# A change to a kernel

A Trainium2 kernel in Tile for eight cores. Each change is traced through the code before it is run; then its result is given, and at the end why.

## The reference

~~~python
import numpy as np
import jax
import jax.numpy as jnp
def _softmax(x, axis=-1):
    return jax.nn.softmax(x, axis=axis)
def _gelu(x):
    return jax.nn.gelu(x, approximate=True)
def _silu(x):
    return jax.nn.silu(x)
def _sigmoid(x):
    return jax.nn.sigmoid(x)
def _layernorm(x, axis=-1, eps=1e-05):
    m = jnp.mean(x, axis=axis, keepdims=True)
    v = jnp.var(x, axis=axis, keepdims=True)
    return (x - m) / jnp.sqrt(v + eps)
def _scatter_add(tgt, idx, src, axis=0):
    return tgt.at[idx].add(src)
def _segment_sum(src, seg, n):
    return jax.ops.segment_sum(src, seg, n)
kernel_name = 'mk_xattn_ffn_d1_seqx_r8_fc8fdf'
def setup_float32(seed: int=0):
    np.random.seed(seed)
    _w = jnp.asarray
    def _rec_inputs():
        import jax
        import jax.numpy as jnp
        _rk = jax.random.key(0)
        x = 7.22e-05 + 1 * jax.random.normal(jax.random.fold_in(_rk, 1), (16, 64, 256), jnp.float32)
        _lenS = 64 - jax.random.randint(jax.random.fold_in(_rk, 7), (16,), 0, max(1, 64 // 4) + 1, jnp.int32)
        _lenS2 = 64 - jax.random.randint(jax.random.fold_in(_rk, 8), (16,), 0, max(1, 64 // 4) + 1, jnp.int32)
        _ctx_2048P = jax.random.normal(jax.random.fold_in(_rk, 11), (16, 16, 256), jnp.float32)
        _ctx_2048c = jax.random.dirichlet(jax.random.fold_in(_rk, 511), 0.3 * jnp.ones((16,), jnp.float32), (16, 64))
        _ctx_2048t = jnp.einsum('bsk,bkd->bsd', _ctx_2048c, _ctx_2048P)
        _ctx_2048t = _ctx_2048t * jax.lax.rsqrt(jnp.mean(jnp.square(_ctx_2048t)) + 1e-12) * 0.953939
        ctx_2048 = 4.13588e-05 + 0.999923 * (_ctx_2048t + 0.3 * jax.random.normal(jax.random.fold_in(_rk, 611), (16, 64, 256), jnp.float32))
        return (x, ctx_2048)
    x, ctx_2048 = _rec_inputs()
    def _L0_xattn_setup():
        import jax, jax.numpy as jnp
        import numpy as np
        N, E, T, H = (8, 64, 256, 8)
        key = jax.random.key(0)
        ks = jax.random.split(key, 6)
        s = 1.0 / np.sqrt(E)
        return {'mask': jax.random.normal(ks[0], (N, E, T), jnp.float32), 'encodings': jax.random.normal(ks[1], (N, E, T), jnp.float32), 'w_in': jax.random.normal(ks[2], (3 * E, E), jnp.float32) * s, 'b_in': jnp.zeros((3 * E,), jnp.float32), 'w_out': jax.random.normal(ks[3], (E, E), jnp.float32) * s, 'b_out': jnp.zeros((E,), jnp.float32), 'w_ct': jax.random.normal(ks[4], (E, E), jnp.float32) * s, 'b_ct': jnp.zeros((E,), jnp.float32), 'local_size': 64}
    _L0_xattn_all = _L0_xattn_setup()
    _L0_xattn_in = {k: v for k, v in _L0_xattn_all.items() if k in ('w_in', 'b_in', 'w_out', 'b_out', 'w_ct', 'b_ct')}
    del _L0_xattn_all
    def _L0_ffn_setup():
        import jax, jax.numpy as jnp
        import numpy as np
        B, S, DIM = (2, 256, 256)
        INTER = 128
        E = 8
        K = 2
        N_SHARED = 1
        ROUTE_SCALE = 1.0
        key = jax.random.key(0)
        ks = jax.random.split(key, 8)
        s_in = 1.0 / np.sqrt(DIM)
        s_hid = 1.0 / np.sqrt(INTER)
        return {'x': jax.random.normal(ks[0], (B, S, DIM), dtype=jnp.float32), 'gate_w': jax.random.normal(ks[1], (E, DIM), dtype=jnp.float32) * s_in, 'w1': jax.random.normal(ks[2], (E, INTER, DIM), dtype=jnp.float32) * s_in, 'w2': jax.random.normal(ks[3], (E, DIM, INTER), dtype=jnp.float32) * s_hid, 'w3': jax.random.normal(ks[4], (E, INTER, DIM), dtype=jnp.float32) * s_in, 'ws1': jax.random.normal(ks[5], (N_SHARED * INTER, DIM), dtype=jnp.float32) * s_in, 'ws2': jax.random.normal(ks[6], (DIM, N_SHARED * INTER), dtype=jnp.float32) * s_hid, 'ws3': jax.random.normal(ks[7], (N_SHARED * INTER, DIM), dtype=jnp.float32) * s_in}
    _L0_ffn_all = _L0_ffn_setup()
    _L0_ffn_in = {k: v for k, v in _L0_ffn_all.items() if k in ('gate_w', 'w1', 'w2', 'w3', 'ws1', 'ws2', 'ws3')}
    del _L0_ffn_all
    return {'x': x, 'ctx_2048': ctx_2048, 'L0_xattn_w_in': _L0_xattn_in['w_in'], 'L0_xattn_b_in': _L0_xattn_in['b_in'], 'L0_xattn_w_out': _L0_xattn_in['w_out'], 'L0_xattn_b_out': _L0_xattn_in['b_out'], 'L0_xattn_w_ct': _L0_xattn_in['w_ct'], 'L0_xattn_b_ct': _L0_xattn_in['b_ct'], 'L0_ffn_gate_w': _L0_ffn_in['gate_w'], 'L0_ffn_w1': _L0_ffn_in['w1'], 'L0_ffn_w2': _L0_ffn_in['w2'], 'L0_ffn_w3': _L0_ffn_in['w3'], 'L0_ffn_ws1': _L0_ffn_in['ws1'], 'L0_ffn_ws2': _L0_ffn_in['ws2'], 'L0_ffn_ws3': _L0_ffn_in['ws3']}
def reference_float32(x, ctx_2048, L0_xattn_w_in, L0_xattn_b_in, L0_xattn_w_out, L0_xattn_b_out, L0_xattn_w_ct, L0_xattn_b_ct, L0_ffn_gate_w, L0_ffn_w1, L0_ffn_w2, L0_ffn_w3, L0_ffn_ws1, L0_ffn_ws2, L0_ffn_ws3):
    import jax
    import jax.numpy as jnp
    def _L0_xattn_ref(mask, encodings, w_in, b_in, w_out, b_out, w_ct, b_ct, local_size):
        import jax, jax.numpy as jnp
        import numpy as np
        N, E, T, H = (8, 64, 256, 8)
        n, e, t = mask.shape
        d = e // H
        x = jnp.transpose(mask, (0, 2, 1))
        qkv = x @ w_in.T + b_in
        q, k, v = jnp.split(qkv, 3, axis=-1)
        q = q.reshape(n, t, H, d)
        k = k.reshape(n, t, H, d)
        v = v.reshape(n, t, H, d)
        scores = jnp.einsum('bqhd,bkhd->bhqk', q, k) / jnp.sqrt(jnp.asarray(d, q.dtype))
        idx = jnp.arange(t)
        band = jnp.abs(idx[:, None] - idx[None, :]) <= local_size
        neg = jnp.asarray(jnp.finfo(scores.dtype).min, scores.dtype)
        scores = jnp.where(band[None, None], scores, neg)
        attn = jax.nn.softmax(scores, axis=-1)
        o = jnp.einsum('bhqk,bkhd->bqhd', attn, v).reshape(n, t, e)
        o = o @ w_out.T + b_out
        o = jnp.transpose(o, (0, 2, 1))
        y = jax.nn.relu(o) * encodings
        out = jnp.einsum('nit,io->not', y, w_ct) + b_ct[None, :, None]
        return out
    def _L0_ffn_ref(x, gate_w, w1, w2, w3, ws1, ws2, ws3):
        import jax, jax.numpy as jnp
        import numpy as np
        B, S, DIM = (2, 256, 256)
        INTER = 128
        E = 8
        K = 2
        N_SHARED = 1
        ROUTE_SCALE = 1.0
        shape = x.shape
        xf = x.reshape(-1, DIM)
        scores = jax.nn.softmax(xf @ gate_w.T, axis=-1)
        weights, idx = jax.lax.top_k(scores, K)
        weights = weights * ROUTE_SCALE
        h = jnp.einsum('td,eid->eti', xf, w1)
        g = jax.nn.silu(h) * jnp.einsum('td,eid->eti', xf, w3)
        eo = jnp.einsum('eti,edi->etd', g, w2)
        comb = jnp.einsum('tke,tk->te', jax.nn.one_hot(idx, E, dtype=xf.dtype), weights)
        y = jnp.einsum('etd,te->td', eo, comb)
        z = jax.nn.silu(xf @ ws1.T) * (xf @ ws3.T) @ ws2.T
        return (y + z).reshape(shape)
    x = x + _L0_xattn_ref(_layernorm(x, axis=-1), ctx_2048, L0_xattn_w_in, L0_xattn_b_in, L0_xattn_w_out, L0_xattn_b_out, L0_xattn_w_ct, L0_xattn_b_ct, 64)
    x = x + _L0_ffn_ref(_layernorm(x, axis=-1), L0_ffn_gate_w, L0_ffn_w1, L0_ffn_w2, L0_ffn_w3, L0_ffn_ws1, L0_ffn_ws2, L0_ffn_ws3)
    return x
_drawn_inputs = setup_float32
def setup_float32(seed=0):
    import zlib
    import numpy as np
    out = dict(_drawn_inputs(seed))
    spreads = {'L0_xattn_b_in': (0.0, 0.1), 'L0_xattn_b_out': (0.0, 0.1), 'L0_xattn_b_ct': (0.0, 0.1)}
    factors = {}
    for name, (base, spread) in spreads.items():
        noise = np.random.default_rng([zlib.crc32(name.encode()), seed]).standard_normal(out[name].shape)
        drawn = base * np.exp(spread * noise) if base else spread * noise
        out[name] = jnp.asarray(drawn.astype(out[name].dtype))
    for name, factor in factors.items():
        out[name] = (out[name] * factor).astype(out[name].dtype)
    return out
def setup_inputs():
    return {k: jnp.asarray(v).astype(jnp.bfloat16) for k, v in setup_float32(0).items()}
def reference(**inputs):
    out = reference_float32(**{k: v.astype(jnp.float32) for k, v in inputs.items()})
    return jax.tree.map(lambda v: v.astype(jnp.bfloat16), out)
~~~

## The kernel

This version passes the check below.

~~~python
from concourse import mybir
from concourse.libnrt import PhysicalAddress, get_dma_mask_from_physical, logical_to_physical_core_id
from concourse.masks import make_identity
F32 = mybir.dt.float32
BF16 = mybir.dt.bfloat16
U32 = mybir.dt.uint32
ALU = mybir.AluOpType
ACTF = mybir.ActivationFunctionType
AX = mybir.AxisListType
ET = mybir.EngineType
LIMIT = 64.0 / 8.0**0.5
def input_shard_spec():
    b = (("core_a", "core_b", "hbm"), None, None)
    return {"x": b, "ctx_2048": b}
def kernel(tc, ins, outs):
    nc = tc.nc
    ins = {k: v[tuple(slice(None) for _ in v.shape)] for k, v in ins.items()}
    out = outs[0][:, :, :]
    with (
        tc.sbuf_pool(name="sb", bufs=1) as sb,
        tc.psum_pool(name="ps", bufs=1) as ps,
        tc.manual_schedule(engines={ET.PE, ET.DVE, ET.Activation, ET.Pool, ET.SP}),
    ):
        _body(tc, nc, ins, out, sb, ps)
def _body(tc, nc, ins, out, sb, ps):
    x = ins["x"].rearrange("b e t -> (b e) t")
    ctx = ins["ctx_2048"].rearrange("b e t -> (b e) t")
    w_in, b_in = ins["L0_xattn_w_in"], ins["L0_xattn_b_in"]
    w_out, b_out = ins["L0_xattn_w_out"], ins["L0_xattn_b_out"]
    w_ct, b_ct = ins["L0_xattn_w_ct"], ins["L0_xattn_b_ct"]
    gate_w = ins["L0_ffn_gate_w"]
    w1, w2, w3 = ins["L0_ffn_w1"], ins["L0_ffn_w2"], ins["L0_ffn_w3"]
    ws1, ws2, ws3 = ins["L0_ffn_ws1"], ins["L0_ffn_ws2"], ins["L0_ffn_ws3"]
    V, S, G, T, Y = nc.vector, nc.scalar, nc.gpsimd, nc.tensor, nc.sync
    def st(shape, dt, name):
        return sb.tile(shape, dt, name=name, tag=name)
    def pS(name, dt=F32):
        return ps.tile([128, 2, 512 if dt == F32 else 1024], dt, name=name, tag="S", bufs=3)
    def pO(c, name, dt=F32):
        return ps.tile([128, 512 if dt == F32 else 1024], dt, name=name, tag=f"o{c}", bufs=1)
    x_sb = st([128, 256], BF16, "x_sb")
    wq = st([128, 2, 64], BF16, "wq")
    wv = st([128, 2, 64], BF16, "wv")
    brow = st([128, 2, 2, 64], BF16, "brow")
    bd4s = st([128, 544], BF16, "bd4s")
    bd4 = bd4s[:, 0:512].rearrange("p (j f) -> p j f", j=4)
    def diag(t, u):
        return t[:].rearrange("p (j f) -> p j f", f=136)[:, :, 64 * u : 64 * u + 64].rearrange(
            "p j (h r) -> p j h r", r=32)[:, :, :, 0:8]
    bd = st([128, 5, 128], BF16, "bd")
    bc = st([128, 3, 1], BF16, "bc")
    bv = bc[:, 2, :]
    gw = st([8, 256], BF16, "gw")
    ctx_sb = st([128, 256], BF16, "ctx_sb")
    w1T = st([128, 2, 1152], BF16, "w1T")
    w3T = st([128, 2, 1152], BF16, "w3T")
    w2T = st([128, 1, 2304], BF16, "w2T")
    S.preload_act_table_set("natural_log_exp_and_others")
    Y.dma_start(out=x_sb[:], in_=x)
    Y.dma_start(out=wq[:], in_=w_in[0:128, :].unsqueeze(1).to_broadcast([128, 2, 64]))
    ones = st([128, 256], BF16, "ones")
    V.memset(ones[:], 1.0)
    V.memset(bd4s[:], 0.0)
    V.memset(brow[:], 0.0)
    for d in range(2):
        Y.dma_start(out=bc[64 * d : 64 * d + 64, :, :], in_=b_in.rearrange("(a e o) -> e a o", a=3, o=1))
    ident = st([128, 128], BF16, "ident")
    make_identity(nc, ident[:])
    G.dma_start(out=wv[0:64, :, :], in_=w_in[128:192, :].unsqueeze(1).to_broadcast([64, 2, 64]))
    G.dma_start(out=wv[64:128, :, :], in_=w_out.unsqueeze(1).to_broadcast([64, 2, 64]))
    def brow_dma(a, src):
        Y.dma_start(out=brow[0:1, a, :, :], in_=src.rearrange("(o u e) -> o u e", o=1, u=1).to_broadcast([1, 2, 64]))
    V.memset(bd[:], 0.0)
    eps = st([128, 1], F32, "eps")
    V.memset(eps[:], 1e-5)
    brow_dma(0, b_out)
    Y.dma_start(out=gw[:], in_=gate_w)
    Y.dma_start(out=ctx_sb[:], in_=ctx)
    for d in range(2):
        Y.dma_start(out=bd[64 * d : 64 * d + 64, 4, 64 * d : 64 * d + 64], in_=w_ct)
    brow_dma(1, b_ct)
    Y.dma_start_transpose(out=w1T[:, :, 0:128], in_=ws1)
    Y.dma_start_transpose(out=w3T[:, :, 0:128], in_=ws3)
    Y.dma_start_transpose(out=w1T[:, :, 128:1152], in_=w1.rearrange("e i d -> (e i) d"))
    Y.dma_start_transpose(out=w3T[:, :, 128:1152], in_=w3.rearrange("e i d -> (e i) d"))
    Y.dma_start_transpose(out=w2T[:, :, 0:256], in_=ws2)
    Y.dma_start_transpose(out=w2T[:, :, 256:2304], in_=w2.rearrange("e d i -> (e d) i"))
    mside = st([128, 64], BF16, "mside")
    mmain = st([128, 128], BF16, "mmain")
    vp = st([128, 2, 4, 4, 32], BF16, "vp")
    vs = st([128, 2, 4, 4, 32], BF16, "vs")
    onesp = st([128, 4, 32], BF16, "onesp")
    oness = st([128, 2, 4, 32], BF16, "oness")
    jmask = st([128, 4], F32, "jmask")
    bqm = st([128, 4], F32, "bqm")
    V.tensor_reduce(out=jmask[:], in_=ident[:].rearrange("p (g j d) -> p j g d", g=4, j=4), axis=AX.XY, op=ALU.add)
    G.tensor_tensor(out=bqm[:], in0=jmask[:], in1=bc[:, 0, :].to_broadcast([128, 4]), op=ALU.mult)
    G.affine_select(out=mmain[:], in_=ones[:, 0:128], pattern=[[1, 128]], compare_op=ALU.is_ge,
                    fill=0.0, base=64, channel_multiplier=-1)
    G.affine_select(out=mmain[:], in_=mmain[:], pattern=[[-1, 128]], compare_op=ALU.is_ge,
                    fill=0.0, base=64, channel_multiplier=1)
    G.affine_select(out=mside[0:64, :], in_=ones[0:64, 0:64], pattern=[[1, 64]], compare_op=ALU.is_ge,
                    fill=0.0, base=0, channel_multiplier=-1)
    G.affine_select(out=mside[64:128, :], in_=ones[64:128, 0:64], pattern=[[-1, 64]], compare_op=ALU.is_ge,
                    fill=0.0, base=0, channel_multiplier=1)
    G.memset(vs[:], 0.0)
    parts = [[1, 2], [3, 4], [5, 6], [7]]
    every = [st([128, len(rs_), 256], BF16, f"every{n}") for n, rs_ in enumerate(parts)]
    for ev in every:
        G.memset(ev[:], 0.0)
    iota8 = st([128, 8], F32, "iota8")
    G.iota(iota8[:], pattern=[[1, 8]], base=0, channel_multiplier=0, allow_small_or_imprecise_dtypes=True)
    V.memset(onesp[:], 0.0)
    V.memset(oness[:], 0.0)
    for j in range(4):
        V.memset(onesp[:, j, 8 * j : 8 * j + 8], 1.0)
    for a in range(2):
        V.tensor_copy(out=oness[64 * a : 64 * a + 64, a], in_=onesp[64 * a : 64 * a + 64])
    stats1 = st([128, 6], F32, "stats1")
    mv1 = st([128, 2], F32, "mv1")
    stats2 = st([128, 2, 6], F32, "stats2")
    mv2 = st([128, 2], F32, "mv2")
    def ln_rstd(mv, n):
        lv = st([128, 1], F32, "lv" + n)
        rstd = st([128, 1], F32, "rstd" + n)
        S.activation(out=lv[:], in_=mv[:, 1:2], func=ACTF.Ln, bias=eps[:])
        S.activation(out=rstd[:], in_=lv[:], func=ACTF.Exp, scale=-0.5)
        return rstd
    def ln_apply(src, dst, mv, rstd):
        V.tensor_scalar(out=dst, in0=src, scalar1=mv[:, 0:1], scalar2=rstd[:], op0=ALU.subtract, op1=ALU.mult)
    dup = lambda t: t[:].rearrange("p a e -> p (a e)")
    warm = pS("warm")
    def dummy(o, k, start=True):
        n = o.shape[-1]
        for _ in range(k):
            T.matmul(o, ones[:, 0:128], ones[:, 0:n], start=start, stop=True, skip_group_check=True)
    tp = pO(1, "tp", BF16)
    dummy(warm[:, 0, 0:256], 10)
    tp2 = pO(0, "tp2", BF16)
    T.transpose(tp[:, 0:128], dup(wq), ident[:])
    dummy(warm[:, 0, 0:256], 4)
    V.bn_stats(out=stats1[:], in_=x_sb[:])
    V.bn_aggr(out=mv1[:], in_=stats1[:])
    tq = tp[:, 0:128].rearrange("p (a e) -> p a e", a=2)
    tq2 = tp2[:, 0:128].rearrange("p (a e) -> p a e", a=2)
    rstd1 = ln_rstd(mv1, "1")
    hb = [slice(0, 64), slice(64, 128)]
    for d in range(2):
        V.tensor_copy(out=bd[hb[d], 0:2, hb[d]], in_=tq[hb[d]])
    xn = st([128, 256], BF16, "xn")
    ln_apply(x_sb[:], xn[:], mv1, rstd1)
    for d in range(2):
        V.tensor_copy(out=diag(bd4s, d)[hb[d]], in_=tq[hb[d], 0, :].rearrange("p (h j d) -> p j h d", h=2, j=4))
    b2 = brow[:].rearrange("p a b e -> p a (b e)")
    kq = pO(1, "kq")
    qo = [pS(f"qx{j}")[:, 0, 0:256] for j in range(3)] + [kq[:, 256:512]]
    T.transpose(tp2[:, 0:128], dup(wv), ident[:])
    for d in range(2):
        S.copy(out=bd[hb[d], 2:4, hb[d]], in_=tq2[hb[d]])
    T.matmul(kq[:, 0:256], bd[:, 1, :], xn[:], start=True, stop=True)
    for j in range(3):
        T.matmul(qo[j], bd4[:, j, :], xn[:], start=True, stop=True)
    V.memset(vp[:], 0.0)
    kT = st([128, 256], BF16, "kT")
    qm = st([128, 4, 256], BF16, "qm")
    gwT = st([128, 2, 2, 8], BF16, "gwT")
    V.tensor_copy(out=kT[:], in_=kq[:, 0:256])
    T.matmul(qo[3], bd4[:, 3, :], xn[:], start=True, stop=True)
    def q_act(j):
        S.activation(out=qm[:, j, :], in_=qo[j], func=ACTF.Identity, bias=bqm[:, j : j + 1])
    def q_dve(j):
        V.tensor_scalar_add(out=qm[:, j, :], in0=qo[j], scalar1=bqm[:, j : j + 1])
    q_act(0)
    q_dve(1)
    q_act(2)
    q_dve(3)
    SC = 1.0 / (8.0 ** 0.5)
    lnD = st([128, 256], F32, "lnD")
    rD = st([128, 256], F32, "rD")
    on = st([128, 256], BF16, "on")
    yT = st([128, 256], BF16, "yT")
    x2 = st([128, 256], F32, "x2")
    nb = st([128, 1], F32, "nb")
    bcol = st([128, 1], F32, "bcol")
    bctx = st([128, 256], BF16, "bctx")
    x2p = {}
    def x2_0(c):
        cs = slice(128 * c, 128 * c + 128)
        T.matmul(x2p[c], b2[:, 1, :], ones[:, 0:128], start=True, stop=False, skip_group_check=True)
        T.matmul(x2p[c], ident[:], x_sb[:, cs], start=False, stop=False, skip_group_check=True)
        T.matmul(x2p[c], bd[:, 4, :], bctx[:, cs], start=False, stop=False, skip_group_check=True)
    def x2_1(c):
        cs = slice(128 * c, 128 * c + 128)
        T.matmul(x2p[c], bd[:, 4, :], yT[:, cs], start=False, stop=True, skip_group_check=True)
    babs = st([128, 1], F32, "babs")
    def attention(n):
        od = {}
        started = set()
        def od_of(c):
            if c not in od:
                od[c] = pO(c, f"od{c}{n}")
            return od[c][:, 0:256].rearrange("p (a q) -> p a q", a=2)
        def pv_mm(c, g, dst, lhs, rhs, qs, last):
            first = (c, g) not in started
            started.add((c, g))
            T.matmul(od_of(c)[32 * g : 32 * g + 32, dst, qs], lhs, rhs, start=first, stop=last, skip_group_check=True)
        def s_mm(out, r, j, ks, qs):
            T.matmul(out, kT[r, ks], qm[r, j, qs], start=True, stop=True)
        def s_main(c, jp):
            ss = [pS(f"s{c}{jp}{pr}{n}") for pr in range(2)]
            cs = slice(128 * c, 128 * c + 128)
            for jj in range(2):
                for g in range(4):
                    s_mm(ss[g // 2][:, g % 2, 128 * jj : 128 * jj + 128], slice(32 * g, 32 * g + 32), 2 * jp + jj, cs, cs)
            return ss
        def s_side():
            ss = [pS(f"ss{pr}{n}") for pr in range(2)]
            for j in range(4):
                for g in range(4):
                    r = slice(32 * g, 32 * g + 32)
                    o_ = ss[g // 2][:, g % 2, 64 * j : 64 * j + 64]
                    s_mm(o_[0:64], r, j, slice(128, 192), slice(64, 128))
                    s_mm(o_[64:128], r, j, slice(64, 128), slice(128, 192))
            return ss
        def e(ss, mask, w, nm_):
            pms = []
            for pr in range(2):
                src = ss[pr][:, :, 0:256]
                p0 = st([128, 2, 256], BF16, f"p0{nm_}{pr}")
                pm = st([128, 2, 256], BF16, f"pm{nm_}{pr}")
                S.activation(out=p0[:], in_=src, func=ACTF.Exp, scale=SC)
                V.tensor_tensor(out=pm[:].rearrange("p g (j f) -> p (g j) f", f=w),
                                in0=p0[:].rearrange("p g (j f) -> p (g j) f", f=w),
                                in1=mask[:].unsqueeze(1).to_broadcast([128, 512 // w, w]), op=ALU.mult)
                pms.append(pm)
            return pms
        def v_main(pms, c, jp):
            for jj in range(2):
                j = 2 * jp + jj
                for dst in (1, 0):
                    for g in range(4):
                        pv_mm(c, g, dst, vp[:, c, g, j, :] if dst == 0 else onesp[:, j, :],
                              pms[g // 2][:, g % 2, 128 * jj : 128 * jj + 128], slice(0, 128),
                              j == 3 and dst == 0)
        def v_side(pms, a):
                for j in range(4):
                    for dst in (1, 0):
                        for g in range(4):
                            pv_mm(a, g, dst, vs[:, a, g, j, :] if dst == 0 else oness[:, a, j, :],
                                  pms[g // 2][:, g % 2, 64 * j : 64 * j + 64], slice(64 - 64 * a, 128 - 64 * a),
                                  False)
        def norm_a(c):
            cs = slice(128 * c, 128 * c + 128)
            S.activation(out=lnD[:, cs], in_=od_of(c)[:, 1], func=ACTF.Ln)
            S.activation(out=rD[:, cs], in_=lnD[:, cs], func=ACTF.Exp, scale=-1.0)
        def norm_b(c):
            cs = slice(128 * c, 128 * c + 128)
            V.tensor_tensor(out=on[:, cs], in0=od_of(c)[:, 0], in1=rD[:, cs], op=ALU.mult)
        po = {}
        def proj_a(c):
            cs = slice(128 * c, 128 * c + 128)
            T.matmul(po[c][:, 0, 0:128], bd[:, 3, :], on[:, cs], start=True, stop=True)
        def proj_b(c):
            cs = slice(128 * c, 128 * c + 128)
            V.scalar_tensor_tensor(out=yT[:, cs], in0=po[c][:, 0, 0:128], scalar=nb[:], in1=ctx_sb[:, cs],
                                   op0=ALU.max, op1=ALU.mult)
        def proj_c(c):
            V.bn_stats(out=stats2[:, c, :], in_=x2p[c])
            S.copy(out=x2[:, 128 * c : 128 * c + 128], in_=x2p[c])
        qkmax = st([128, 2], F32, "qkmax")
        pv = pO(0, "pv")
        dummy(pv[:, 384:512], 4)
        s0 = s_main(0, 0)
        V.tensor_reduce(out=qkmax[:, 0:1], in_=kT[:], axis=AX.X, op=ALU.max, apply_absolute_value=True)
        for c in range(2):
            cs = slice(128 * c, 128 * c + 128)
            T.matmul(pv[:, cs], xn[:, cs], bd[:, 2, :], start=True, stop=True)
        T.matmul(pv[:, 256:257], bd[:, 3, :], bv, start=True, stop=False)
        T.matmul(pv[:, 256:257], b2[:, 0, :], ones[:, 0:1], start=False, stop=True)
        qu = pO(1, "qu")
        T.matmul(qu[:, 0:256], bd[:, 0, :], xn[:], start=True, stop=True)
        for c in range(2):
            T.matmul(qu[:, 256 + 8 * c : 264 + 8 * c], gw[:, 128 * c : 128 * c + 128], ident[0:8, 0:8],
                     start=True, stop=True)
        vpf = vp[:].rearrange("p c g j f -> p (c g) (j f)")
        vsrc = pv[:, 0:256].rearrange("p (cg j d) -> p cg j d", cg=8, j=4)
        for j in range(4):
            V.tensor_copy(out=vpf[:, :, 40 * j : 40 * j + 8], in_=vsrc[:, :, j, :])
        V.tensor_scalar_mul(out=nb[:], in0=pv[:, 256:257], scalar1=-1.0)
        G.tensor_copy(out=vs[0:64, 0], in_=vp[0:64, 1])
        G.tensor_copy(out=vs[64:128, 1], in_=vp[64:128, 0])
        G.tensor_scalar(out=bcol[:], in0=nb[:], scalar1=-1.0, scalar2=None, op0=ALU.mult)
        G.tensor_scalar(out=bctx[:], in0=ctx_sb[:], scalar1=bcol[:], scalar2=None, op0=ALU.mult)
        s1 = s_side()
        dummy(qu[:, 384:512], 9)
        p0 = e(s0, mmain, 128, "a")
        p1 = e(s1, mside, 64, "c")
        s2 = s_main(0, 1)
        od_of(0)
        v_main(p0, 0, 0)
        p2 = e(s2, mmain, 128, "b")
        s3 = s_main(1, 0)
        v_side(p1, 0)
        V.tensor_reduce(out=qkmax[:, 1:2], in_=qu[:, 0:256], axis=AX.X, op=ALU.max, apply_absolute_value=True)
        V.tensor_reduce(out=babs[:], in_=bc[:, 0, :], axis=AX.X, op=ALU.max, apply_absolute_value=True)
        gpv = qu[:, 256:272].rearrange("p (c e) -> p c e", c=2)
        V.tensor_copy(out=gwT[:, :, 0, :], in_=gpv)
        V.tensor_scalar_mul(out=gwT[:, :, 1, :], in0=gpv, scalar1=-0.5)
        p3 = e(s3, mmain, 128, "d")
        s4 = s_main(1, 1)
        v_main(p2, 0, 1)
        v_side(p1, 1)
        v_main(p3, 1, 0)
        po[0] = pS(f"po0{n}")
        po[1] = pS(f"po1{n}")
        x2p[0] = po[0][:, 1, 0:128]
        x2_0(0)
        wm = pS("wm")
        p4 = e(s4, mmain, 128, "e")
        norm_a(0)
        norm_b(0)
        v_main(p4, 1, 1)
        proj_a(0)
        norm_a(1)
        proj_b(0)
        x2p[1] = pO(0, "x2p1")[:, 0:128]
        x2_0(1)
        dummy(wm[:, 0, 0:128], 2)
        x2_1(0)
        norm_b(1)
        dummy(wm[:, 0, 0:128], 6)
        proj_a(1)
        proj_b(1)
        proj_c(0)
        dummy(wm[:, 0, 0:128], 6)
        x2_1(1)
        fallback(qkmax)
        proj_c(1)
    def fallback(qkmax):
        prod = st([128, 1], F32, "prod")
        pmax = st([1, 1], F32, "pmax")
        flag = st([1, 1], mybir.dt.int32, "flag")
        G.tensor_tensor(out=babs[:], in0=babs[:], in1=qkmax[:, 1:2], op=ALU.add)
        G.tensor_tensor(out=prod[:], in0=qkmax[:, 0:1], in1=babs[:], op=ALU.mult)
        G.tensor_reduce(out=pmax[:], in_=prod[:], axis=AX.C, op=ALU.max)
        G.tensor_scalar(out=flag[:], in0=pmax[:], scalar1=LIMIT, scalar2=None, op0=ALU.is_gt)
        def tail(ds, o):
            S.activation(out=lnD[:], in_=ds[:], func=ACTF.Ln)
            S.activation(out=rD[:], in_=lnD[:], func=ACTF.Exp, scale=-1.0)
            V.tensor_tensor(out=on[:], in0=o, in1=rD[:], op=ALU.mult)
            pt = pS("ptf")
            T.matmul(pt[:, 0, 0:256], bd[:, 3, :], on[:], start=True, stop=True)
            V.scalar_tensor_tensor(out=yT[:], in0=pt[:, 0, 0:256], scalar=nb[:], in1=ctx_sb[:], op0=ALU.max, op1=ALU.mult)
            main1, ptx = x2p[1], pS("ptx")
            for c in range(2):
                x2p[c] = ptx[:, c, 0:128]
                x2_0(c)
                x2_1(c)
            V.bn_stats(out=stats2[:, 0, :], in_=x2p[0])
            S.copy(out=x2[:, 0:128], in_=x2p[0])
            V.tensor_copy(out=main1, in_=x2p[1])
            x2p[1] = main1
        unsafe = nc.values_load(flag[0:1, 0:1], min_val=0, max_val=1)
        with tc.If(unsafe != 0):
            _row_max_fallback(nc, st, pS, pO, ident, ones, kT, qm, vp, tail)
    attention("")
    xn2 = st([128, 256], BF16, "xn2")
    V.bn_aggr(out=mv2[:], in_=stats2[:])
    rstd2 = ln_rstd(mv2, "2")
    S.preload_act_table_set("silu_and_others")
    wm = pS("wm2")
    xnT = [st([128, 128], BF16, f"xnT{c}") for c in range(2)]
    dummy(wm[:, 0, 0:128], 8)
    xtp = [pO(c, f"xtp{c}", BF16) for c in range(2)]
    for c in range(2):
        cs = slice(128 * c, 128 * c + 128)
        ln_apply(x2[:, cs], xn2[:, cs], mv2, rstd2)
        T.transpose(xtp[c][:, 0:128], xn2[:, cs], ident[:])
    for c in range(2):
        V.tensor_copy(out=xnT[c][:], in_=xtp[c][:, 0:128])
    grp = [[1, 2, 3, 4], [5, 0], [6, 7, 8]]
    gs = [slice(0, 512), slice(512, 768), slice(768, 1152)]
    hs = [pS("h0"), None, pS("h2")]
    def h_mm(gi, a, c):
        w = (w1T, w3T)[a]
        for k, e in enumerate(grp[gi]):
            T.matmul(hs[gi][:, a, 128 * k : 128 * k + 128], w[:, c, e * 128 : (e + 1) * 128], xnT[c][:],
                     start=c == 0 and k == 0 and (gi != 1 or a == 0), stop=c == 1 and k == len(grp[gi]) - 1, skip_group_check=True)
    m8 = st([128, 8], F32, "m8")
    nmh = st([128, 1], F32, "nmh")
    t8 = st([128, 8], F32, "t8")
    den = st([128, 8], F32, "den")
    r8 = st([128, 8], F32, "r8")
    p8 = st([128, 8], F32, "p8")
    sm = st([128, 1], F32, "sm")
    rs = st([128, 1], F32, "rs")
    lr = st([128, 8], F32, "lr")
    cb = st([128, 8], F32, "cb")
    comb = st([128, 9], BF16, "comb")
    ix = st([128, 8], U32, "ix")
    sl = st([128, 9 * 128], BF16, "sl")
    u = st([128, 9 * 128], BF16, "u")
    gT = st([128, 9 * 128], BF16, "gT")
    cbs = st([128, 9 * 128], BF16, "cbs")
    def wid(gi):
        return 128 * len(grp[gi])
    def silu(gi):
        S.activation(out=sl[:, gs[gi]], in_=hs[gi][:, 0, 0 : wid(gi)], func=ACTF.Silu)
    def umul(gi):
        V.tensor_tensor(out=u[:, gs[gi]], in0=sl[:, gs[gi]], in1=hs[gi][:, 1, 0 : wid(gi)], op=ALU.mult)
    h_mm(0, 0, 0)
    pg = [pO(0, "pg0"), pO(1, "pg1")]
    for a in range(2):
        for c in range(2):
            T.matmul(pg[a][:, 0:16], xnT[c][:], gwT[:, c].rearrange("p a e -> p (a e)"), start=(c == 0), stop=(c == 1))
    h_mm(0, 1, 0)
    h_mm(0, 0, 1)
    h_mm(0, 1, 1)
    V.tensor_reduce(out=nmh[:], in_=pg[0][:, 8:16], axis=AX.X, op=ALU.min)
    S.activation(out=t8[:], in_=pg[1][:, 0:8], func=ACTF.Tanh, bias=nmh[:], scale=0.5)
    hs[1] = pO(1, "h1")[:].rearrange("p (a f) -> p a f", a=2)
    for c in range(2):
        for a in range(2):
            h_mm(1, a, c)
    h_mm(2, 0, 0)
    V.max(out=m8[:], in_=pg[0][:, 0:8])
    V.max_index(out=ix[:], in_max=m8[:], in_values=pg[0][:, 0:8])
    V.tensor_scalar(out=lr[:], in0=iota8[:], scalar1=ix[:, 0:1], scalar2=None, op0=ALU.is_equal)
    V.tensor_scalar(out=den[:], in0=t8[:], scalar1=-1.0, scalar2=1.0, op0=ALU.mult, op1=ALU.add)
    V.scalar_tensor_tensor(out=cb[:], in0=iota8[:], scalar=ix[:, 1:2], in1=lr[:], op0=ALU.is_equal, op1=ALU.add)
    V.reciprocal(out=r8[:], in_=den[:])
    V.scalar_tensor_tensor(out=comb[:, 1:9], in0=r8[:], scalar=0.5, in1=cb[:], op0=ALU.subtract, op1=ALU.mult)
    V.tensor_scalar(out=p8[:], in0=r8[:], scalar1=-0.5, scalar2=0.0, op0=ALU.add, op1=ALU.add, accum_out=sm[:])
    silu(0)
    silu(1)
    cS = pS("cS")
    cB = [cS[:, 0], pO(0, "cB1"), cS[:, 1]]
    def cb_mm(gi):
        for k, e in enumerate(grp[gi]):
            T.matmul(cB[gi][:, 128 * k : 128 * k + 128], comb[:, e : e + 1].to_broadcast([128, 128]), ident[:],
                     start=True, stop=True)
    cb_mm(0)
    V.tensor_copy(out=comb[:, 0:1], in_=sm[:])
    cb_mm(1)
    umul(0)
    umul(1)
    S.copy(out=cbs[:, gs[0]], in_=cB[0])
    S.copy(out=cbs[:, gs[1]], in_=cB[1][:, 0:256])
    h_mm(2, 1, 0)
    for a in range(2):
        h_mm(2, a, 1)
    cb_mm(2)
    silu(2)
    V.tensor_tensor(out=gT[:, gs[0]], in0=u[:, gs[0]], in1=cbs[:, gs[0]], op=ALU.mult)
    V.tensor_tensor(out=gT[:, gs[1]], in0=u[:, gs[1]], in1=cbs[:, gs[1]], op=ALU.mult)
    V.reciprocal(out=rs[:], in_=sm[:])
    umul(2)
    S.copy(out=cbs[:, gs[2]], in_=cB[2][:, 0:384])
    V.tensor_tensor(out=gT[:, gs[2]], in0=u[:, gs[2]], in1=cbs[:, gs[2]], op=ALU.mult)
    py = pS("py")
    order = [e for g in grp for e in g]
    for n, k in enumerate([0, 1, 2, 3, 4, 5, 6, 7, 8]):
        e = order[k]
        T.matmul(py[:, 0, 0:256], gT[:, 128 * k : 128 * k + 128], w2T[:, 0, 256 * e : 256 * e + 256],
                 start=(n == 0), stop=(n == 8))
    yo = st([128, 256], BF16, "yo")
    V.scalar_tensor_tensor(out=yo[:], in0=py[:, 0, 0:256], scalar=rs[:], in1=x2[:], op0=ALU.mult, op1=ALU.add)
    ov = out.rearrange("(r b) e t -> (b e) r t", r=8)
    with tc.collective(replica_groups=[list(range(8))], shared_outs=[ev[:] for ev in every], sems=4) as cc:
        for arm in tc.SwitchCoreId([ET.Pool]):
            rank = arm.logical % 8
            phys = [
                logical_to_physical_core_id(arm.logical - rank + r, arm.node_id_4, trn_type="TRN2") for r in range(8)
            ]
            root = PhysicalAddress.from_phys(phys[0])
            masks = [get_dma_mask_from_physical(p, phys[0]) for p in phys]
            if rank:
                (part,) = [n for n, rs_ in enumerate(parts) if rank in rs_]
                cc.remote_dma(every[part][:, parts[part].index(rank), :], yo[:], remote_sem=cc.sems[part],
                              pid=root.pnc, routing_id=arm.pa.rid, dma_engine_mask=masks[rank])
            else:
                cc.wait_entry_barrier(synchronizes=[ev[:] for ev in every])
                for n, rs_ in enumerate(parts):
                    cc.wait_inc(cc.sems[n], sum(bin(masks[r]).count("1") for r in rs_), acquire=[every[n][:]])
    Y.dma_start(out=ov[:, 0], in_=yo[:])
    for n, rs_ in enumerate(parts):
        (Y, Y, S, Y)[n].dma_start(out=ov[:, rs_[0] : rs_[-1] + 1], in_=every[n][:])
def _row_max_fallback(nc, st, pS, pO, ident, ones, kT, qm, vp, tail):
    V, S, G, T = nc.vector, nc.scalar, nc.gpsimd, nc.tensor
    band = st([128, 2, 256], BF16, "band")
    G.memset(band[:], 1.0)
    for c in range(2):
        for sg in (1, -1):
            G.affine_select(out=band[:, c, :], in_=band[:, c, :], pattern=[[-sg, 256]], compare_op=ALU.is_ge,
                            fill=0.0, base=64 + sg * 128 * c, channel_multiplier=sg)
    off = st([128, 2, 256], F32, "off")
    V.tensor_scalar(out=off[:], in0=band[:], scalar1=-1.0, scalar2=1e30, op0=ALU.add, op1=ALU.mult)
    jm = st([128, 4], F32, "jm")
    V.tensor_reduce(out=jm[:], in_=ident[:].rearrange("p (g j d) -> p j g d", g=4, j=4), axis=AX.XY, op=ALU.add)
    km = st([128, 4, 256], BF16, "km")
    for j in range(4):
        V.tensor_scalar_mul(out=km[:, j, :], in0=kT[:], scalar1=jm[:, j : j + 1])
    qa = st([128, 256], BF16, "qa")
    qf = st([128, 256], F32, "qf")
    V.tensor_reduce(out=qf[:], in_=qm[:].rearrange("p j q -> p q j"), axis=AX.X, op=ALU.add)
    V.tensor_copy(out=qa[:], in_=qf[:])
    nmq = st([128, 2, 4, 32], BF16, "nmq")
    V.memset(nmq[:], 0.0)
    t = st([128, 4, 256], F32, "fbt")
    m = st([128, 2, 2], F32, "fbm")
    for jp in range(2):
        for pr in range(2):
            for c in range(2):
                s = pS(f"fb{jp}{pr}{c}")
                for gg in range(2):
                    r = slice(64 * pr + 32 * gg, 64 * pr + 32 * gg + 32)
                    T.matmul(s[:, gg, :], qa[r, 128 * c : 128 * c + 128],
                             km[r, 2 * jp : 2 * jp + 2, :].rearrange("p j k -> p (j k)"), start=True, stop=True)
                V.tensor_tensor(out=t[:], in0=s[:].rearrange("p g (j k) -> p (g j) k", j=2),
                                in1=off[:, c, :].unsqueeze(1).to_broadcast([128, 4, 256]), op=ALU.add)
                V.tensor_reduce(out=m[:].rearrange("p g j -> p (g j)"), in_=t[:], axis=AX.X, op=ALU.max)
                dst = nmq[:, c, 2 * pr : 2 * pr + 2, :].rearrange("p g (j r) -> p g j r", r=8)[:, :, 2 * jp : 2 * jp + 2, :]
                V.tensor_scalar_mul(out=dst[:, :, :, 0], in0=m[:], scalar1=-1.0)
                V.scalar_tensor_tensor(out=dst[:, :, :, 1], in0=m[:], scalar=-1.0, in1=dst[:, :, :, 0],
                                       op0=ALU.mult, op1=ALU.subtract)
    nmp = pS("nmp", BF16)
    for c in range(2):
        T.transpose(nmp[:, 0, 128 * c : 128 * c + 128], nmq[:, c].rearrange("p g r -> p (g r)"), ident[:])
    nm = st([128, 4, 256], BF16, "nm")
    for j in range(4):
        V.tensor_scalar_mul(out=nm[:, j, :], in0=nmp[:, 0, 0:256], scalar1=jm[:, j : j + 1])
    ds = st([128, 256], F32, "fbds")
    V.memset(ds[:], 0.0)
    od = pS("fbod")
    d, o = od[:, 0], od[:, 1, 0:256]
    for jp in range(2):
        for c in range(2):
            for pr in range(2):
                s = pS(f"fs{jp}{c}{pr}")
                for gg in range(2):
                    r = slice(64 * pr + 32 * gg, 64 * pr + 32 * gg + 32)
                    for l, src, first in ((kT[r, 128 * c : 128 * c + 128], qm, True), (ones[r, 0:128], nm, False)):
                        T.matmul(s[:, gg, :], l, src[r, 2 * jp : 2 * jp + 2, :].rearrange("p j k -> p (j k)"),
                                 start=first, stop=not first)
                cl = st([128, 2, 512], F32, "fbc")
                p = st([128, 4, 256], BF16, "fbp")
                V.tensor_scalar_min(out=cl[:], in0=s[:], scalar1=200.0)
                S.activation(out=p[:].rearrange("p a q -> p (a q)"), in_=cl[:].rearrange("p a q -> p (a q)"),
                             func=ACTF.Exp, scale=8.0**-0.5)
                V.tensor_tensor(out=p[:], in0=p[:], in1=band[:, c, :].unsqueeze(1).to_broadcast([128, 4, 256]),
                                op=ALU.mult)
                for gg in range(2):
                    g = 2 * pr + gg
                    gs = slice(32 * g, 32 * g + 32)
                    T.matmul(d[gs, :], ones[:, 0:32], p[:, 2 * gg : 2 * gg + 2, :].rearrange("p a q -> p (a q)"),
                             start=c == 0, stop=c == 1, skip_group_check=True)
                    for jj in range(2):
                        T.matmul(o[gs, :], vp[:, c, g, 2 * jp + jj, :], p[:, 2 * gg + jj, :],
                                 start=jp == 0 and c == 0 and jj == 0, stop=jp == 1 and c == 1 and jj == 1,
                                 skip_group_check=True)
        for jj in range(2):
            V.scalar_tensor_tensor(out=ds[:], in0=d[:, 256 * jj : 256 * jj + 256], scalar=jm[:, 2 * jp + jj : 2 * jp + jj + 1],
                                   in1=ds[:], op0=ALU.mult, op1=ALU.add)
    tail(ds, o)
~~~

## The check

Each version is built for the chip and then run in the instruction-level simulator with its race detector on. The run must end, and the outputs must be finite and agree with the reference within bounds. A version can fail by a data race, a semaphore race, a deadlock, NaN or inf, wrong values, a read of memory that it has not written, or a refusal by the build. The simulator fills memory that was never written with NaN and refuses most reads of bytes that still belong to an earlier tile. Tile gives a tile its slot at its first write; tiles of one tag take their slots in the order in which the code first writes them, while other ready work may be reordered; a deadlock over slots is found when the kernel is built.

## Change 1, to the kernel above

~~~diff
--- before.py
+++ after.py
@@ -106,8 +106,6 @@
     G.memset(vs[:], 0.0)
     parts = [[1, 2], [3, 4], [5, 6], [7]]
     every = [st([128, len(rs_), 256], BF16, f"every{n}") for n, rs_ in enumerate(parts)]
-    for ev in every:
-        G.memset(ev[:], 0.0)
     iota8 = st([128, 8], F32, "iota8")
     G.iota(iota8[:], pattern=[[1, 8]], base=0, channel_multiplier=0, allow_small_or_imprecise_dtypes=True)
     V.memset(onesp[:], 0.0)
@@ -204,14 +202,15 @@
             first = (c, g) not in started
             started.add((c, g))
             T.matmul(od_of(c)[32 * g : 32 * g + 32, dst, qs], lhs, rhs, start=first, stop=last, skip_group_check=True)
-        def s_mm(out, r, j, ks, qs):
-            T.matmul(out, kT[r, ks], qm[r, j, qs], start=True, stop=True)
-        def s_main(c, jp):
+        def s_mm(out, r, j, ks, qs, start=True):
+            T.matmul(out, kT[r, ks], qm[r, j, qs], start=start, stop=True, skip_group_check=not start)
+        def s_main(c, jp, one=False):
             ss = [pS(f"s{c}{jp}{pr}{n}") for pr in range(2)]
             cs = slice(128 * c, 128 * c + 128)
             for jj in range(2):
                 for g in range(4):
-                    s_mm(ss[g // 2][:, g % 2, 128 * jj : 128 * jj + 128], slice(32 * g, 32 * g + 32), 2 * jp + jj, cs, cs)
+                    s_mm(ss[g // 2][:, g % 2, 128 * jj : 128 * jj + 128], slice(32 * g, 32 * g + 32), 2 * jp + jj, cs, cs,
+                         not one or jj == 0)
             return ss
         def s_side():
             ss = [pS(f"ss{pr}{n}") for pr in range(2)]
@@ -222,13 +221,20 @@
                     s_mm(o_[0:64], r, j, slice(128, 192), slice(64, 128))
                     s_mm(o_[64:128], r, j, slice(64, 128), slice(128, 192))
             return ss
-        def e(ss, mask, w, nm_):
+        def mask_mm(tile):
+            for gg in range(2):
+                T.matmul(tile[:, gg, 0:256].rearrange("p (j q) -> p j q", j=2), ident[:],
+                         mneg[:].unsqueeze(1).to_broadcast([128, 2, 128]), start=False, stop=True, skip_group_check=True)
+        def e(ss, mask, w, nm_, added=()):
             pms = []
             for pr in range(2):
                 src = ss[pr][:, :, 0:256]
                 p0 = st([128, 2, 256], BF16, f"p0{nm_}{pr}")
                 pm = st([128, 2, 256], BF16, f"pm{nm_}{pr}")
                 S.activation(out=p0[:], in_=src, func=ACTF.Exp, scale=SC)
+                if pr in added:
+                    pms.append(p0)
+                    continue
                 V.tensor_tensor(out=pm[:].rearrange("p g (j f) -> p (g j) f", f=w),
                                 in0=p0[:].rearrange("p g (j f) -> p (g j) f", f=w),
                                 in1=mask[:].unsqueeze(1).to_broadcast([128, 512 // w, w]), op=ALU.mult)
@@ -287,6 +293,11 @@
         for j in range(4):
             V.tensor_copy(out=vpf[:, :, 40 * j : 40 * j + 8], in_=vsrc[:, :, j, :])
         V.tensor_scalar_mul(out=nb[:], in0=pv[:, 256:257], scalar1=-1.0)
+        mneg = st([128, 128], BF16, "mneg")
+        G.memset(mneg[:], 0.0)
+        for sg in (1, -1):
+            G.affine_select(out=mneg[:], in_=mneg[:], pattern=[[sg, 128]], compare_op=ALU.is_ge,
+                            fill=-1e30, base=64, channel_multiplier=-sg)
         G.tensor_copy(out=vs[0:64, 0], in_=vp[0:64, 1])
         G.tensor_copy(out=vs[64:128, 1], in_=vp[64:128, 0])
         G.tensor_scalar(out=bcol[:], in0=nb[:], scalar1=-1.0, scalar2=None, op0=ALU.mult)
@@ -303,23 +314,24 @@
         v_side(p1, 0)
         V.tensor_reduce(out=qkmax[:, 1:2], in_=qu[:, 0:256], axis=AX.X, op=ALU.max, apply_absolute_value=True)
         V.tensor_reduce(out=babs[:], in_=bc[:, 0, :], axis=AX.X, op=ALU.max, apply_absolute_value=True)
+        p3 = e(s3, mmain, 128, "d")
+        s4 = s_main(1, 1, True)
+        mask_mm(s4[1])
+        v_main(p2, 0, 1)
         gpv = qu[:, 256:272].rearrange("p (c e) -> p c e", c=2)
         V.tensor_copy(out=gwT[:, :, 0, :], in_=gpv)
         V.tensor_scalar_mul(out=gwT[:, :, 1, :], in0=gpv, scalar1=-0.5)
-        p3 = e(s3, mmain, 128, "d")
-        s4 = s_main(1, 1)
-        v_main(p2, 0, 1)
         v_side(p1, 1)
         v_main(p3, 1, 0)
         po[0] = pS(f"po0{n}")
         po[1] = pS(f"po1{n}")
         x2p[0] = po[0][:, 1, 0:128]
-        x2_0(0)
         wm = pS("wm")
-        p4 = e(s4, mmain, 128, "e")
+        p4 = e(s4, mmain, 128, "e", (1,))
         norm_a(0)
         norm_b(0)
         v_main(p4, 1, 1)
+        x2_0(0)
         proj_a(0)
         norm_a(1)
         proj_b(0)
@@ -328,11 +340,10 @@
         dummy(wm[:, 0, 0:128], 2)
         x2_1(0)
         norm_b(1)
-        dummy(wm[:, 0, 0:128], 6)
         proj_a(1)
         proj_b(1)
         proj_c(0)
-        dummy(wm[:, 0, 0:128], 6)
+        dummy(wm[:, 0, 0:128], 8)
         x2_1(1)
         fallback(qkmax)
         proj_c(1)
@@ -363,6 +374,8 @@
         unsafe = nc.values_load(flag[0:1, 0:1], min_val=0, max_val=1)
         with tc.If(unsafe != 0):
             _row_max_fallback(nc, st, pS, pO, ident, ones, kT, qm, vp, tail)
+        for ev in every:
+            G.memset(ev[:], 0.0)
     attention("")
     xn2 = st([128, 256], BF16, "xn2")
     V.bn_aggr(out=mv2[:], in_=stats2[:])
@@ -370,7 +383,7 @@
     S.preload_act_table_set("silu_and_others")
     wm = pS("wm2")
     xnT = [st([128, 128], BF16, f"xnT{c}") for c in range(2)]
-    dummy(wm[:, 0, 0:128], 8)
+    dummy(wm[:, 0, 0:128], 12)
     xtp = [pO(c, f"xtp{c}", BF16) for c in range(2)]
     for c in range(2):
         cs = slice(128 * c, 128 * c + 128)
~~~

### Trace

1. The diff, in order.
   - The early memsets of `every0..3` go.
   - `s_mm` and `s_main` gain a start flag. With `one=True`, the jj=1 matmuls use start=False.
   - New `mask_mm` adds `mneg` into columns 0:256 of both banks of an S tile.
   - `e` gains `added`, which returns `p0` unmultiplied for the listed pairs.
   - New tile `mneg`, one memset and two selects on Pool.
   - `p3`, `s4` and `v_main(p2, 0, 1)` move ahead of the `gwT` copies (tile `qu`, tag o1).
   - `x2_0(0)` moves after `v_main(p4, 1, 1)`.
   - Dummies: 6+6 on `wm` become 8; `wm2` goes from 8 to 12.
   - The `every` memsets reappear at the end of `fallback`.

2. Start flags in `s_main(1, 1, True)`.
   - Tiles are [128, 2, 512] fp32, two banks each; group g uses `ss[g // 2]`, bank `g % 2`. jj is the outer loop.
   - First trips: jj=0, g=0..3, each start=True into columns 0:128 of its own bank. By the Trainium skill's PSUM page, such a matmul clears the bits of the whole 2 KiB bank on the quadrants written, here all four since M=128, and sets those of columns 0:128.
   - Last trips: jj=1, g=0..3, start=False into columns 128:256. Does this add onto an older tile's data? The bits there were cleared by jj=0 in the same bank, so it overwrites and sets them.
   - No later start=True hits that bank while the tile lives. `skip_group_check=not start` covers the reopened group. `s4[0]` therefore holds the same scores as before.

3. `mask_mm(s4[1])`.
   - For gg=0 and 1 the output is `tile[:, gg, 0:256]` as [128, 2, 128]: 256 columns, inside one bank. The moving operand is `mneg` repeated twice by a step-0 dim, also 256 columns. Both operands are bf16 in SBUF.
   - With `ident` stationary, out[m, n] gains mneg[m, n]. Bits are set on all 256 columns, so both halves add.
   - Zeros of `ident` times -1e30 stay finite, so no NaN arises.

4. Row tiles in one bank.
   - The score matmul for g=2 uses array rows 64:96 and the mask matmul uses all 128 rows, in the same bank with no wait between. Can they collide?
   - The warned case is different row tiles running concurrently. The full-array matmul needs rows 64:96 itself, so it is not a disjoint tile that could run beside g=2; the same holds for g=3 in bank 1.
   - The TensorE page states that matmuls start and complete in program order. The collision measured between two TensorE writes came from row tiles of one tiling mode; this mix of sizes is not stated directly. The overlap of rows plus in-order completion leaves no identified conflict.

5. Mask contents.
   - `mmain` keeps 64 - p + q >= 0 and 64 + p - q >= 0.
   - `mneg`: sg=1 gives pattern [1, 128], channel -1, base 64; sg=-1 gives pattern [-1, 128], channel 1, base 64. These are the same two tests, with 0 kept and -1e30 filled.
   - Rows are keys and columns queries, and the band is symmetric. After `scale=SC`, masked entries are about -3.5e29 and Exp gives 0, equal to the former multiply by 0. A kept entry adds 0.

6. `e(s4, mmain, 128, "e", (1,))`.
   - pr=0 still multiplies by `mmain`. pr=1 appends `p0e1`, bf16 [128, 2, 256], the shape that `v_main` indexes.
   - The tile `pme1` is made and never written. A slot is taken at first write, and nothing reads it, so no stale read follows.
   - Pair 0 has no mask added and pair 1 does: `mask_mm(s4[1])` matches `added=(1,)`. No pair is masked twice or left unmasked.

7. `mneg` ordering.
   - It is a local of `attention`, assigned before `mask_mm` is called. The writer is Pool and the reader PE, a plain tile dependency.
   - Pool's `mneg` work needs nothing from PE. The `vs` copies behind it still run before `v_side` can need them, so no cycle. Memset and selects touch the same partitions per core, with dependencies tracked in any case. It costs 256 bytes per partition.

8. The moved `gwT` copies and tag o1.
   - o1 has one slot: `qu`, then `od1`. Readers of `qu` are the `qkmax[:, 1:2]` reduce and the two `gwT` copies, and the first write of `od1` is in `v_side(p1, 1)`. Is a `qu` read now behind that write? No: the copies are still coded before `v_side(p1, 1)`.
   - Deadlock? PE at `v_side(p1, 1)` waits for DVE's copies; these stand behind the `p3` multiplies, which wait for ACT's exps of `s3`. `s3` was issued on PE before `v_side(p1, 0)`, so it is already past.
   - `v_main(p2, 0, 1)`, ahead of it on PE, needs `p2`, which is earlier still on DVE. The chain ends.

9. S slots, three of them.
   - The order stays s10a, s10b, s11a, s11b, `po0`, `wm`, `po1`.
   - First writes: `x2_0(0)` writes `po0`, now after `v_main(p4, 1, 1)`; then `dummy(wm, 2)`; then `proj_a(1)` writes `po1`. That is the former order.
   - `po0` takes the slot freed by the exp of s10b, and `wm` and `po1` those freed by the exps of s11a and s11b. None of these exps waits on PE work behind the taker.

10. `x2_0(0)` moved.
   - It writes bank 1 of `po0`; `proj_a(0)` writes bank 0. `bctx` comes from Pool much earlier in the code.
   - `x2_1(0)` still follows it, with start=False onto its bits. `proj_c(0)` reads afterwards.

11. Dummies.
   - All use start=True, in columns 0:128 of bank 0 of `wm`. No live sum shares those banks, since `x2p[0]` is in `po0` and `x2p[1]` in o0. `wm` is first written by the remaining `dummy(…, 2)`. `wm2` holds nothing else.

12. `every` memsets.
   - They stand after the `with tc.If` block at the outer indentation, so they run unconditionally on each core. Between the old and new places nothing in the code reads or writes `every`.
   - Can a peer's write land before rank 0's memset and be zeroed? The tiles are in `shared_outs=[ev[:] for ev in every]`, with `wait_entry_barrier(synchronizes=...)`. The memsets precede the collective in code and on Pool's queue, and the declared tiles make the entry depend on them. The final DMAs on other ranks still read written bytes.
   - The barrier's own implementation is not printed; this order is the one it is declared for.

13. Weighing. No failing step appears. The riskiest new access is the accumulating `mask_mm(s4[1])` onto groups opened with a single start per bank; `not one or jj == 0`, with jj outermost, closes it. What remains open is the mixed array sizes in one bank and the unseen barrier code. The forecast is a pass.

Verdict before the run: it passes the check (chance of passing: 87 in 100).

### Result

The version passed the check.

## Why change 1 passed

A near version gave wrong values:

~~~text
AssertionError: relative error 3.745630e-02 > 2e-2
assert 0.03745629931156359 < 0.02
~~~

From that version to this one (the hunks that bear on the fault; 5 others are left out):

~~~diff
--- before.py
+++ after.py
@@ -211,12 +203,13 @@
             started.add((c, g))
             T.matmul(od_of(c)[32 * g : 32 * g + 32, dst, qs], lhs, rhs, start=first, stop=last, skip_group_check=True)
-        def s_mm(out, r, j, ks, qs):
-            T.matmul(out, kT[r, ks], qm[r, j, qs], start=True, stop=True)
-        def s_main(c, jp):
+        def s_mm(out, r, j, ks, qs, start=True):
+            T.matmul(out, kT[r, ks], qm[r, j, qs], start=start, stop=True, skip_group_check=not start)
+        def s_main(c, jp, one=False):
             ss = [pS(f"s{c}{jp}{pr}{n}") for pr in range(2)]
             cs = slice(128 * c, 128 * c + 128)
             for jj in range(2):
                 for g in range(4):
-                    s_mm(ss[g // 2][:, g % 2, 128 * jj : 128 * jj + 128], slice(32 * g, 32 * g + 32), 2 * jp + jj, cs, cs)
+                    s_mm(ss[g // 2][:, g % 2, 128 * jj : 128 * jj + 128], slice(32 * g, 32 * g + 32), 2 * jp + jj, cs, cs,
+                         not one or jj == 0)
             return ss
         def s_side():
@@ -231,6 +224,6 @@
         def mask_mm(tile):
             for gg in range(2):
-                T.matmul(tile[:, gg, 0:256], ident[:], mneg[:].rearrange("p j q -> p (j q)"), start=False, stop=True,
-                         skip_group_check=True)
+                T.matmul(tile[:, gg, 0:256].rearrange("p (j q) -> p j q", j=2), ident[:],
+                         mneg[:].unsqueeze(1).to_broadcast([128, 2, 128]), start=False, stop=True, skip_group_check=True)
         def e(ss, mask, w, nm_, added=()):
             pms = []
@@ -318,5 +316,5 @@
         V.tensor_reduce(out=babs[:], in_=bc[:, 0, :], axis=AX.X, op=ALU.max, apply_absolute_value=True)
         p3 = e(s3, mmain, 128, "d")
-        s4 = s_main(1, 1)
+        s4 = s_main(1, 1, True)
         mask_mm(s4[1])
         v_main(p2, 0, 1)
~~~

The fragile access is `mask_mm(s4[1])`, whose start=False matmuls must add `mneg` to scores already in columns 0:256. By the Trainium skill's PSUM page, a start matmul clears the written-bits of its whole 2 KiB bank on the quadrants it writes and sets only its own columns. A matmul without start adds where the bit is set and overwrites where it is clear.

In the passing version `not one or jj == 0` gives one start per bank. jj=0 clears the bank and sets columns 0:128; jj=1 finds 128:256 clear, overwrites and sets them. Both halves then accumulate the mask.

The near version called `s_main(1, 1)`, so `s_mm` used `start=True` for jj=1 too. That cleared the bits of columns 0:128, and the mask matmul replaced the jj=0 scores by 0 or -1e30. Exp turned them into 1 or 0: finite, uniform weights in the band for j=2, groups 2 and 3, main block c=1. The result was `relative error 3.745630e-02 > 2e-2`. The message names no buffer, but these lines account for finite wrong values. The different spelling of the operands in `mask_mm` addresses the same 256 output columns; the near version's definition of `mneg` is not printed, but its flattened rows have to fill those columns too.

The unchanged kernel also starts twice per bank, but nothing accumulates on those scores afterwards.

The trace in hindsight. The forecast was right. Step 2 decided it: one clearing per bank at jj=0, then jj=1 into clear bits, so step 3's mask adds to both halves. Step 4 reasoned from overlapping rows and in-order completion about a mix of tile sizes; the run reported nothing there, which settles the check and not the chip. Step 12 rested on the entry barrier's unprinted code; the moved memsets raised no complaint in the run. The slot order in step 9 recounts correctly: `po0` follows the second tile of `s3`, then `wm` and `po1` follow the two of `s4`.

To carry over. When a start=False matmul is added on top of several groups packed into one PSUM bank, check that on each quadrant only the first matmul in that bank carries start. A later start on other columns leaves the earlier data in place but makes the next accumulation overwrite it.
